# A change to a kernel

A Trainium2 kernel in raw Bass. Each change is traced through the code before it is run; then its result is given, and at the end why.

## The inputs

The reference program's inputs, by name, type and shape:

~~~text
L0_attn_x: float32 [1, 1024, 256]
L0_attn_Wq: float32 [256, 256]
L0_attn_bq: float32 [256]
L0_attn_Wk: float32 [256, 256]
L0_attn_bk: float32 [256]
L0_attn_Wv: float32 [256, 256]
L0_attn_bv: float32 [256]
L0_attn_Wo: float32 [256, 256]
L0_attn_bo: float32 [256]
L0_ffn_gate_w: float32 [16, 256]
L0_ffn_gate_b: float32 [16]
L0_ffn_w1: float32 [16, 176, 256]
L0_ffn_b1: float32 [16, 176]
L0_ffn_w2: float32 [16, 256, 176]
L0_ffn_b2: float32 [16, 256]
L0_ffn_w3: float32 [16, 176, 256]
L0_ffn_b3: float32 [16, 176]
L0_ffn_ws1: float32 [352, 256]
L0_ffn_bs1: float32 [352]
L0_ffn_ws2: float32 [256, 352]
L0_ffn_bs2: float32 [256]
L0_ffn_ws3: float32 [352, 256]
L0_ffn_bs3: float32 [352]
L1_attn_W_qkv: float32 [256, 3072]
L1_attn_W_out: float32 [2048, 256]
L1_attn_s: float32 [1, 8, 4]
L1_ffn_ln1_w: float32 [256]
L1_ffn_ln2_w: float32 [256]
L1_ffn_Wq: float32 [256, 256]
L1_ffn_Wk: float32 [256, 256]
L1_ffn_Wv: float32 [256, 256]
L1_ffn_Wo: float32 [256, 256]
L1_ffn_A: float32 [256, 16]
L1_ffn_B: float32 [16, 1024]
L1_ffn_W_in_base: float32 [1024, 256]
L1_ffn_W_up_base: float32 [1024, 256]
L1_ffn_W_down: float32 [256, 1024]
L2_attn_Wq: float32 [2048, 256]
L2_attn_Wk: float32 [2048, 256]
L2_attn_Wv: float32 [2048, 256]
L2_attn_Wg: float32 [2048, 256]
L2_attn_Wo: float32 [256, 2048]
L2_attn_Ws1: float32 [16, 256]
L2_attn_Ws2: float32 [1024, 16]
L2_attn_bs2: float32 [1024]
L2_attn_g_norm_weight: float32 [128]
L2_ffn_gate: float32 [256, 32]
L2_ffn_gate_up_proj: float32 [32, 256, 192]
L2_ffn_down_proj: float32 [32, 96, 256]
L3_attn_Wq: float32 [256, 256]
L3_attn_Wv: float32 [256, 256]
L3_attn_Wg: float32 [256, 256]
L3_attn_Wo: float32 [256, 256]
L3_attn_beta: float32 [16]
L3_attn_ln_g: float32 [256]
L3_attn_ln_b: float32 [256]
L3_ffn_gate_weight: float32 [16, 256]
L3_ffn_expert_bias: float32 [16]
L3_ffn_gate_proj: float32 [16, 128, 256]
L3_ffn_up_proj: float32 [16, 128, 256]
L3_ffn_down_proj: float32 [16, 256, 128]
L3_ffn_shared_gate: float32 [128, 256]
L3_ffn_shared_up: float32 [128, 256]
L3_ffn_shared_down: float32 [256, 128]
~~~

## The kernel

This version passes the check below. Parts that the changes do not touch are left out, as marked.

~~~python
import numpy as np
import concourse.bass as bass
from concourse import mybir
from contextlib import ExitStack
F32 = mybir.dt.float32
F32R = mybir.dt.float32r
BF16 = mybir.dt.bfloat16
ALU = mybir.AluOpType
ACT = mybir.ActivationFunctionType
AX = mybir.AxisListType
P = 128
T = 1024
D = 256
DC = D // P
HALF = 512
NH = T // HALF
TB = T // P
BIG = 3.0e38
C_ONES, C_IDENT, C_ZERO, C_ONE = 0, 128, 256, 384
C_MISC = 512
C_COLS = 1024
def half(h):
    return slice(h * HALF, (h + 1) * HALF)
# ... lines 24 to 30 stand in the diff
        self.xh = sb("x_norm_h", [P, DC, T], F32R)
        self.xl = sb("x_norm_l", [P, DC, T], F32R)
        self.mean_w = sb("mean_w", [P, P])
        self.ident = sb("ident", [P, P])
        self.zero_r = sb("zero_r", [P, P], F32R)
        self.ones_r = sb("ones_r", [P, P], F32R)
        self.ident_b = sb("ident_b", [P, P], BF16)
        self.eps5 = sb("eps5", [P, 1])
        self.eps6 = sb("eps6", [P, 1])
    def pool_copy(self, pool, dst, src):
        one = self.ones_r[:, 0:1].bitcast(F32)
        for _ in range(len(src.shape) - 2):
            one = one.unsqueeze(1)
        return pool.tensor_tensor(dst, src, one.to_broadcast(list(src.shape)), ALU.mult)
def load_inputs(nc, core, x_in, consts):
    x_loaded, c_loaded, made = map(nc.alloc_semaphore, ("x_loaded", "c_loaded", "c_made"))
    with nc.Block() as block:
        @block.sync
        def _(sp):
            sp.dma_start(core.x[:, :, :], x_in).then_inc(x_loaded, 16)
            sp.wait_ge(x_loaded, 16)
        @block.scalar
        def _(act):
            act.dma_start(core.mean_w[:, :], consts[:, C_ONES:C_ONES + P]).then_inc(c_loaded, 16)
            act.dma_start(core.ident[:, :], consts[:, C_IDENT:C_IDENT + P]).then_inc(c_loaded, 16)
            act.wait_ge(c_loaded, 32)
        @block.gpsimd
        def _(pool):
            pool.memset(core.eps5[:, :], 1e-5).then_inc(made, 1)
            pool.memset(core.eps6[:, :], 1e-6).then_inc(made, 1)
            pool.wait_ge(c_loaded, 32)
            pool.tensor_scalar(core.zero_r[:, :], core.ident[:, :], 0.0, None, ALU.mult).then_inc(made, 1)
            pool.tensor_scalar(core.ones_r[:, :], core.ident[:, :], 0.0, 1.0, ALU.mult, ALU.add).then_inc(made, 1)
            pool.tensor_copy(core.ident_b[:, :], core.ident[:, :]).then_inc(made, 1)
            pool.wait_ge(made, 5)
def store_output(nc, core, out):
    stored = nc.alloc_semaphore("stored")
    with nc.Block() as block:
        @block.sync
        def _(sp):
            sp.dma_start(out, core.x[:, :, :]).then_inc(stored, 16)
            sp.wait_ge(stored, 16)
def norm(nc, core, name, src, center, eps, dst=None, gain=None, split=True, shift=None):
    dst = core.xn if dst is None else dst
    with ExitStack() as ctx:
        sem = lambda n: nc.alloc_semaphore(f"{name}_{n}")
        sb = lambda n, shape, dt=F32: ctx.enter_context(nc.sbuf_tensor(f"{name}_{n}", shape, dt))
        mean_ready, xc_ready, sq_ready, var_ready, std_ready = map(sem, ("mean", "xc", "sq", "var", "std"))
        rstd_ready, spread, xn_ready, hi_ready, lo_ready, scaled = map(
# ... lines 80 to 84 left out
        block = ctx.enter_context(nc.Block())
# ... lines 86 to 146 left out
        def _(pool):
            if split and gain is None:
                for h in range(NH):
                    pool.wait_ge(hi_ready, DC * h + 1)
                    pool.tensor_tensor(core.xl[:, 0, half(h)], dst[:, 0, half(h)],
                                       core.xh[:, 0, half(h)].bitcast(F32), ALU.subtract).then_inc(lo_ready, 1)
        @block.scalar
        def _(act):
# ... lines 155 to 158 left out
            for h in range(NH):
                act.wait_ge(var_ready, h + 1)
                act.activation(std[:, h * HB:(h + 1) * HB], core.bank[2 + h][:, 0:HB], ACT.Sqrt,
                               bias=eps[:, :]).then_inc(std_ready, 1)
            if split:
                for h in range(NH):
                    for c in range(DC):
                        act.wait_ge(xn_ready, DC * h + c + 1)
                        act.activation(core.xh[:, c, half(h)], dst[:, c, half(h)], ACT.Copy,
                                       scale=1.0 if gain is None else gain[:, c:c + 1]).then_inc(hi_ready, 1)
def resplit(nc, core, name, gain):
    hi_ready, lo_ready = nc.alloc_semaphore(f"{name}_hi"), nc.alloc_semaphore(f"{name}_lo")
    with nc.Block() as block:
        @block.scalar
        def _(act):
            for h in range(NH):
                for c in range(DC):
                    act.activation(core.xh[:, c, half(h)], core.xn[:, c, half(h)], ACT.Copy,
                                   scale=gain[:, c:c + 1]).then_inc(hi_ready, 1)
        @block.vector
        def _(dve):
            for h in range(NH):
                for c in range(DC):
                    dve.wait_ge(hi_ready, DC * h + c + 1)
                    dve.scalar_tensor_tensor(core.xl[:, c, half(h)], core.xn[:, c, half(h)], gain[:, c:c + 1],
                                             core.xh[:, c, half(h)].bitcast(F32), ALU.mult,
                                             ALU.subtract).then_inc(lo_ready, 1)
# ... lines 186 to 197 left out
def moe(nc, core, name, w_dram, n_chunks, n_ahead, kind=None, E=16, top_k=0, gate_w=None, bias_row=None, sel_w=None,
# ... lines 199 to 201 left out
    G, U, DN, B, WCOLS = ffn_cols(kc)
    first = shared if routed else n_chunks
    with ExitStack() as ctx:
        sem = lambda n: nc.alloc_semaphore(f"{name}_{n}")
        sb = lambda n, shape, dt=F32: ctx.enter_context(nc.sbuf_tensor(f"{name}_{n}", shape, dt))
# ... lines 207 to 213 left out
        bias = sb("bias", [P, 2, 2])
# ... lines 215 to 254 left out
        block = ctx.enter_context(nc.Block())
# ... lines 256 to 264 left out
        def _(sp):
            def load(c, i, slot):
                if not isinstance(c, int) or c >= 2:
                    sp.wait_ge(raw_free, c - 1)
                sp.dma_start(raw[:, slot, :], w_dram[c]).then_inc(w_in[slot], 16)
            chunks(sp, load)
# ... lines 271 to 548 left out
    sp, act, low = block_engines
# ... lines 550 to 561 left out
def gemm3(pe, out, wh, wl, xh, xl, first=True, last=True):
# ... lines 563 to 568 left out
def decay_attention(nc, core, w_dram, cols_dram):
    with ExitStack() as outer:
# ... lines 571 to 577 left out
        V, Q, G, O = (j * D for j in range(4))
        with ExitStack() as ctx:
            sem = lambda n: nc.alloc_semaphore(f"l3a_{n}")
# ... lines 581 to 584 left out
                sem, ("hi", "lo", "cols", "lam", "v", "q", "g"))
# ... lines 586 to 589 left out
            def _(sp):
                load_split((sp, None, None), raw, wh, wl, srcs, w_in, hi, lo, None)
                sp.dma_start(cols[:, :, :], cols_dram).then_inc(cols_in, 16)
            @block.scalar
            def _(act):
                load_split((None, act, None), raw, wh, wl, srcs, w_in, hi, lo, None)
                act.wait_ge(cols_in, 16)
                act.activation(lam[:, :], cols[:, 0, :], ACT.Sigmoid).then_inc(lam_ready, 1)
                for n in range(DC * NH):
                    m, h = n // NH, n % NH
                    act.wait_ge(g_ready, n + 1)
                    act.activation(gate[:, m, half(h)], core.bank[4 + n][:, :], ACT.Silu).then_inc(gate_ready, 1)
            @block.gpsimd
            def _(pool):
                load_split((None, None, pool), raw, wh, wl, srcs, w_in, hi, lo, None)
# ... lines 605 to 639 left out
        with ExitStack() as ctx:
            sem = lambda n: nc.alloc_semaphore(f"l3o_{n}")
# ... lines 642 to 644 left out
            def _(dve):
                for h in range(NH):
                    for c in range(DC):
                        dve.tensor_tensor(y[:, c, half(h)], y[:, c, half(h)], gate[:, c, half(h)],
                                          ALU.mult).then_inc(yg, 1)
                    for c in range(DC):
                        dve.wait_ge(yh, DC * h + c + 1)
                        dve.tensor_tensor(core.xl[:, c, half(h)], y[:, c, half(h)], core.xh[:, c, half(h)].bitcast(F32),
                                          ALU.subtract).then_inc(yl, 1)
                add_banks(dve, core, out_ready, added)
            @block.scalar
            def _(act):
                for h in range(NH):
                    for c in range(DC):
                        act.wait_ge(yg, DC * h + c + 1)
                        act.activation(core.xh[:, c, half(h)], y[:, c, half(h)], ACT.Copy).then_inc(yh, 1)
            @block.tensor
            def _(pe):
                for h in range(NH):
                    pe.wait_ge(yl, DC * (h + 1))
                    for m in range(DC):
                        w = slice(O + m * P, O + (m + 1) * P)
                        gemm3(pe, core.bank[DC * h + m][:, :], [wh[:, k, w] for k in range(DC)],
                              [wl[:, k, w] for k in range(DC)], [core.xh[:, k, half(h)] for k in range(DC)],
                              [core.xl[:, k, half(h)] for k in range(DC)]).then_inc(out_ready, 1)
# ... lines 670 to 675 left out
def project(nc, core, name, n_chunks, w_dram, tables, out, bias, v_w, v_bias, v_out, v_heads, v_dim,
# ... lines 677 to 679 left out
    NV = v_heads * v_dim
    with ExitStack() as ctx:
        sem = lambda n: nc.alloc_semaphore(f"{name}_{n}")
        sb = lambda n, shape, dt=F32: ctx.enter_context(nc.sbuf_tensor(f"{name}_{n}", shape, dt))
# ... lines 684 to 704 left out
        block = ctx.enter_context(nc.Block())
# ... lines 706 to 734 left out
        def _(sp):
            def load(c, i, slot):
                sp.wait_ge(raw_free, c + 1)
                sp.dma_start(raw[:, slot, :], w_dram[c]).then_inc(w_in[slot], 16)
            chunks(sp, load)
# ... lines 740 to 863 left out
        at = lambda slot, ev: due.setdefault(slot, []).append(ev)
# ... lines 865 to 901 left out
def attend(nc, core, name, qk, n_q, k_dram, v, on, scale, causal, groups, spread_dram, masks_dram, sink=None, staging=None):
    HEADS = 8
# ... lines 904 to 909 left out
    NS, NA = len(tiles), len(segs)
    SL = NS * per
    GT = SL * NB
    NP = 12
    first = [("A", 0, a, i) for a in range(per) for i in range(NA)]
# ... lines 915 to 923 left out
    RING = (0, 1, 6, 7)
    def ring_uses(events):
        order = [ev for ev in events if ev[0] in ("A", "M", "DEN", "R")]
        return {ev: u for u, ev in enumerate(order)}, -(-len(order) // len(RING)) * len(RING)
    start_ring, U0 = ring_uses(start)
    ring, NU = ring_uses(plan)
    last_ring, NL = ring_uses(last_plan)
    with ExitStack() as ctx:
        credit = {}
        def sem(n, start_at=0):
            s = nc.alloc_semaphore(f"{name}_{n}")
            credit[s.name] = start_at
            return s
# ... lines 937 to 942 left out
        sb = lambda n, shape, dt=F32: ctx.enter_context(nc.sbuf_tensor(f"{name}_{n}", shape, dt))
        c_in, prep, mseg_set = sem("c_in"), sem("prep"), sem("mseg_set")
        q_in = [sem(f"q_in{a}") for a in range(per)]
        kn_in = sem("kn_in")
        q_hi, k_hi, parts = sem("q_hi", 0), sem("k_hi", 0), sem("parts", 0)
        kn_steps, kc, v_copied = sem("kn_steps"), sem("kc"), sem("v_copied")
        a_ready, a_read = sem("a_ready"), sem("a_read", len(RING))
        m_steps, m_rows, m_copied = sem("m_steps"), sem("m_rows", per if causal else 0), sem("m_copied")
        s_ready, p_ready, av_done = sem("s_ready", 1), sem("p_ready", 2), sem("av_done", NP)
        ou_done, on_done, r_steps = sem("ou_done", 2), sem("on_done", 2), sem("r_steps", 3)
        sum_done, den_done, sinks = sem("sum_done", NP), sem("den_done", 1), sem("sinks", per)
        MW = P if causal else 2 * P
        spread = sb("spread", [P, TB])
        mk = sb("mk", [P, 2, MW], BF16)
        qa1 = sb("qa1", [P, per, T], F32R) if causal else core.xl
        QA = lambda par, a: qa1[:, a, :] if par else (core.xh if a < 2 else core.xl)[:, a % 2, :]
        mseg = sb("mseg", [P, per, TB, NH])
        mrow = sb("mrow", [P, per, TB])
        negm = sb("negm", [P, per, P - R0], F32R)
        prob = sb("prob", [P, NP, HALF])
        den = sb("den", [P, TB, per])
        if causal:
            mk_raw = sb("mk_raw", [P, 2, MW])
# ... lines 966 to 968 left out
            ou = sb("ou", [P, T])
            rx = sb("rx", [P, TB, per, vw])
# ... lines 971 to 973 left out
            st_q = sb("st_q", [P, 2, T])
            ql = sb("ql", [P, 2, 2, T], F32R)
            kn = sb("kn", [P, 2, T], F32R)
            k2 = sb("k2", [P, 2, T], F32R)
            k1 = sb("k1", [P, 2, T], F32R)
# ... lines 979 to 984 left out
            sk = sb("sk", [P, groups * HEADS])
            sk8 = sb("sk8", [P, groups * HEADS])
            esink = sb("esink", [P, 2, per, TB])
            one_col = sb("one_col", [P, 1])
        block = ctx.enter_context(nc.Block())
# ... lines 990 to 1219 left out
        def _(act):
            act.wait_ge(prep, 2 if causal else 4)
            give(act, p_ready, ou_done, sinks)
            def body(g, events, uses, u0, nxt):
                for ev in events:
# ... lines 1225 to 1238 left out
                    elif kind == "S":
# ... lines 1240 to 1251 left out
                        act.activation(prob[:, n % NP, 0:w], core.bank[2 + n % 2][:, c0:c0 + w], ACT.Exp,
                                       scale=scale).then_inc(p_ready, 1)
# ... lines 1254 to 1260 left out
                    elif kind == "M":
# ... lines 1262 to 1266 left out
                        act.activation(esink[:, b % 2, a, :], negm[:, a, 0:TB].bitcast(F32), ACT.Exp,
                                       bias=sk[:, a:a + 1] if g is None else sk[:, bass.ds(n * per + a, 1)],
                                       scale=scale).then_inc(sinks, 1)
# ... lines 1270 to 1274 left out
                    elif kind == "KC" and not causal:
                        G = next_group(g)
# ... lines 1277 to 1280 left out
                    elif kind == "VC":
                        G = next_group(g)
# ... lines 1283 to 1290 left out
        def _(dve):
# ... lines 1292 to 1295 left out
            def body(g, events, uses, u0, nxt):
                for ev in events:
                    kind = ev[0]
                    if ev in uses:
                        u = uses[ev]
                        u_ = u0 + u
                        ps = core.bank[RING[u % len(RING)]]
# ... lines 1303 to 1315 left out
                    elif kind == "KP":
                        a = ev[1]
                        G = next_group(g)
# ... lines 1319 to 1323 left out
                    elif kind == "KC" and not causal:
                        G = next_group(g)
# ... lines 1326 to 1328 left out
                    elif kind == "A":
                        b, a, i = ev[1:]
                        qb, s = segs[i]
# ... lines 1332 to 1335 left out
                    elif kind == "X":
# ... lines 1337 to 1344 left out
                        else:
                            wait(dve, sinks, n * per + (a + 1 - per))
                            s8 = sk8[:, a:a + 1] if g is None else sk8[:, bass.ds(n * per + a, 1)]
                            dve.tensor_scalar(out, mrow[:, a, :], s8, -1.0, ALU.max, ALU.mult).then_inc(m_steps, 1)
                    elif kind == "M":
                        b, a = ev[1:]
                        if causal:
                            dve.wait_ge(m_copied, batch_no(g, b) * per + (a + 1))
                            wait(dve, a_read, u_)
                        else:
                            spread_rows(dve, ql[:, b % 2, a, :], ps[:, 0:P])
                            dve.wait_ge(m_rows, batch_no(g, b) * per + (a + 1))
                        dve.sem_inc(a_read, 1)
                    elif kind == "DEN":
                        b = ev[1]
                        base = g * (3 * NB) + 3 * b
                        sums = ps[:, 0:TB * per].rearrange("p (t a) -> p t a", a=per)
                        if causal:
                            dve.tensor_copy(den[:, :, :], sums).then_inc(r_steps, 1)
                        else:
                            wait(dve, sinks, g * (NB * per) + (b + 1) * per)
                            dve.tensor_tensor(den[:, :, :], sums, esink[:, b % 2, :, :].rearrange("p a t -> p t a"),
                                              ALU.add).then_inc(r_steps, 1)
                        wait(dve, r_steps, base + 1)
                        dve.sem_inc(a_read, 1)
                        dve.reciprocal(den[:, :, :], den[:, :, :]).then_inc(r_steps, 1)
                        wait(dve, r_steps, base + 2)
                        dve.tensor_copy(rx if not causal else rx[:, :, :, :],
                                        den[:, :, :].unsqueeze(3).to_broadcast([P, TB, per, vw])
                                        ).then_inc(r_steps, 1)
                    elif kind == "R":
                        b, h = ev[1:]
                        done = g * (2 * NB) + (2 * b + h)
                        c = g * NB + b
                        dst = (on[:, c:c + 1, half(h)] if isinstance(c, int) else on[:, bass.ds(c, 1), half(h)]
                               ).rearrange("p a t -> p (a t)")
                        wait(dve, ou_done, done + 1)
                        dve.tensor_tensor(dst, ou[:, half(h)], ps[:, :], ALU.mult).then_inc(on_done, 1)
                        wait(dve, on_done, done + 1)
                        dve.sem_inc(a_read, 1)
                if unused(uses):
# ... lines 1386 to 1391 stand in the diff
        sb = lambda n, shape, dt=F32: ctx.enter_context(nc.sbuf_tensor(f"{name}_{n}", shape, dt))
        w_in = [sem("w_in0"), sem("w_in1")]
        raw_free, w_split, oh_ready, ol_ready, y_done, added, b_in = map(
            sem, ("raw_free", "w_split", "oh", "ol", "y", "added", "b_in"))
        raw = sb("raw", [P, 2, D])
        wh = sb("wh", [P, 2, D], F32R)
        wl = sb("wl", [P, 2, D], F32R)
        oh = sb("ohi", [P, 2, T], F32R)
        ol = sb("olo", [P, 2, T], F32R)
        bc = sb("bc", [P, DC])
        block = ctx.enter_context(nc.Block())
        def chunks(eng, body):
            with eng.Fori(0, n_chunks // 2) as i:
                for slot in range(2):
                    body(i * 2 + slot, i, slot)
        @block.sync
        def _(sp):
            sp.dma_start(bc[:, :], bias).then_inc(b_in, 16)
            def load(c, i, slot):
                sp.wait_ge(raw_free, c + 1)
                sp.dma_start(raw[:, slot, :], w_dram[c]).then_inc(w_in[slot], 16)
            chunks(sp, load)
        @block.gpsimd
        def _(pool):
            pool.sem_inc(raw_free, 2)
            def split(c, i, slot):
# ... lines 1418 to 1422 left out
                pool.tensor_tensor(wl[:, slot, :], raw[:, slot, :], wh[:, slot, :].bitcast(F32),
                                   ALU.subtract).then_inc(w_split, 1)
# ... lines 1425 to 1428 left out
        def _(act):
            def high(c, i, slot):
                act.wait_ge(y_done, c + 1)
                src = on[:, bass.ds(c, 1), :].rearrange("p a t -> p (a t)")
                act.activation(oh[:, slot, :], src, ACT.Copy).then_inc(oh_ready, 1)
            chunks(act, high)
        @block.vector
        def _(dve):
            def low(c, i, slot):
# ... lines 1438 to 1443 left out
            for m in range(DC):
                for h in range(NH):
                    ps = core.bank[DC * h + m][:, :]
# ... lines 1447 to 1468 left out
def low_state(nc, core, w_dram, t_h, t_l):
    with ExitStack() as ctx:
        sem = lambda n: nc.alloc_semaphore("ls_" + n)
        sb = lambda n, shape, dt=F32: ctx.enter_context(nc.sbuf_tensor("ls_" + n, shape, dt))
        w_in, split, ready, hi, lo = map(sem, ("w", "sp", "rd", "hi", "lo"))
# ... lines 1474 to 1476 left out
        block = ctx.enter_context(nc.Block())
        @block.sync
        def _(sp):
            sp.dma_start(w[:, :, :], w_dram).then_inc(w_in, 16)
        @block.tensor
        def _(pe):
            pe.wait_ge(split, 2)
            for h in range(NH):
                gemm3(pe, core.bank[h][:, :], [wh[:, k, :] for k in range(DC)], [wl[:, k, :] for k in range(DC)],
                      [core.xh[:, k, half(h)] for k in range(DC)],
                      [core.xl[:, k, half(h)] for k in range(DC)]).then_inc(ready, 1)
        @block.scalar
        def _(act):
            for h in range(NH):
                act.wait_ge(ready, h + 1)
                act.activation(t_h[:, half(h)], core.bank[h][:, :], ACT.Copy).then_inc(hi, 1)
        @block.vector
        def _(dve):
            dve.wait_ge(w_in, 16)
            dve.tensor_copy(wh[:, :, :], w[:, :, :]).then_inc(split, 1)
            dve.wait_ge(split, 1)
            dve.tensor_tensor(wl[:, :, :], w[:, :, :], wh[:, :, :].bitcast(F32), ALU.subtract).then_inc(split, 1)
            for h in range(NH):
                dve.wait_ge(hi, h + 1)
                dve.tensor_tensor(t_l[:, half(h)], core.bank[h][:, :], t_h[:, half(h)].bitcast(F32),
                                  ALU.subtract).then_inc(lo, 1)
def state_attention(nc, core, a):
    NQ = 4
    DK = 128
    uses = [(("v", t), t % 4) for t in range(TB)] + [(("g", t), t % 4) for t in range(TB)]
    scores = lambda p: [(("s", p, h), h) for h in range(NH)]
# ... lines 1508 to 1531 left out
    for key, b in uses:
        nth[key] = count[b]
        count[b] += 1
    with ExitStack() as ctx:
        sem = lambda n: nc.alloc_semaphore("l2a_" + n)
        sb = lambda n, shape, dt=F32: ctx.enter_context(nc.sbuf_tensor("l2a_" + n, shape, dt))
# ... lines 1538 to 1542 left out
        c_in, vw_in, gw_in, sw_in, wo_in = map(sem, ("c_in", "vw_in", "gw_in", "sw_in", "wo_in"))
# ... lines 1544 to 1592 left out
        block = ctx.enter_context(nc.Block())
# ... lines 1594 to 1898 left out
        def _(dve):
# ... lines 1900 to 1904 left out
            with dve.Fori(0, NQ) as g:
# ... lines 1906 to 1914 left out
                for p in range(2):
# ... lines 1916 to 1953 left out
                    def invert(h):
                        dve.wait_ge(summed, g * 4 + (2 * p + h + 1))
                        dve.reciprocal(enz[:, half(h)], cs[:, half(h)]).then_inc(enz_ready, 1)
# ... lines 1957 to 1968 left out
                    def add_states(name_, st, ready, h):
                        for t in range(4 * h, min(4 * h + 4, TB - 1)):
# ... lines 1971 to 1973 left out
                            ps = bank(key)[:, (t % 4) * P:(t % 4 + 1) * P]
# ... lines 1975 to 1993 left out
                    for h in range(NH):
                        key = ("tok", p, h)
                        t = slice(4 * h, 4 * h + 4)
                        ps = bank(key)[:, :].rearrange("p (t a m) -> p t a m", a=2, m=64)
# ... lines 1998 to 2064 left out
                    for h in range(NH):
                        for m in range(DC):
                            key = ("wo", p, m, h)
                            dve.wait_ge(full[bank_of[key]], at(g, key))
                            dve.tensor_tensor(core.x[:, m, half(h)], core.x[:, m, half(h)], bank(key)[:, :],
                                              ALU.add).then_inc(free[bank_of[key]], 1)
                    dve.wait_ge(free[bank_of[key]], at(g, key) + 1)
def layer3(nc, core, a):
# ... lines 2073 to 2075 left out
    moe(nc, core, "f3", a["l3_w"], 17, 3, "groups", 16, 4, a["l3_gate"], a["l3_ebias"], a["sel16"], None, 1)
# ... lines 2077 to 2082 left out
def layer0_attention(nc, core, a):
    norm(nc, core, "n0a", core.x, True, core.eps5)
    with nc.sbuf_tensor("a0_on", [P, 4, T], F32) as on:
        small_attention(nc, core, "a0", a, "l0a", on, core.x, a["l0a_tab"], a["l0a_bv"], True)
def small_attention(nc, core, name, a, key, on, dst, tables, v_bias, add_x):
    with nc.sbuf_tensor(name + "_qk", [P, 4, T], F32) as qk, \
            nc.sbuf_tensor(name + "_v", [P, TB, 16, 32], F32) as v, \
            nc.sbuf_tensor(name + "_staging", [P, 2, 4, T], F32) as staging:
        one = core.ones_r[:, 0:1].bitcast(F32).unsqueeze(1)
        zero = core.zero_r[:, 0:1].bitcast(F32).unsqueeze(1)
        fills = [(v[:, :, :, 16:32], one.unsqueeze(1).to_broadcast([P, TB, 16, 16])),
                 (staging[:, 0, :, :], zero.to_broadcast([P, 4, T])),
                 (staging[:, 1, :, :], one.to_broadcast([P, 4, T]))]
        project(nc, core, name + "p", 4, a[key + "_w"], tables, qk, True, a[key + "_wv"], v_bias, v, 16, 16, fills)
        attend(nc, core, name + "h", qk, 2, None, v, on, 0.25, True, 2, a["spread"], a["causal"], staging=staging)
    out_product(nc, core, name + "o", on, 4, a[key + "_wo"], a[key + "_bo"], dst, add_x)
def layer1_attention(nc, core, a):
    norm(nc, core, "n1a", core.x, True, core.eps5)
    with nc.sbuf_tensor("a1_qk", [P, 20, T], F32) as qk:
        with nc.sbuf_tensor("a1_v", [P, TB, 8, 64], F32) as v:
            project(nc, core, "a1p", 20, a["l1a_w"], a["l1a_tab"], qk, False, a["l1a_wv"], None, v, 8, 64)
            keys = nc.dram_tensor("l1_keys", (4, P, T), F32).ap()
            keys_out = nc.alloc_semaphore("l1a_keys_out")
            with nc.Block() as block:
                @block.sync
                def _(sp):
# ... lines 2109 to 2115 stand in the diff
        g_in, r_added = nc.alloc_semaphore("l1f_g"), nc.alloc_semaphore("l1f_r")
        with nc.Block() as block:
            @block.sync
            def _(sp):
                sp.dma_start(gains[:, :, :], a["l1f_gains"]).then_inc(g_in, 16)
                sp.wait_ge(g_in, 16)
        with nc.sbuf_tensor("l1f_r", [P, DC, T], F32) as r:
            norm(nc, core, "n1f", core.x, True, core.eps5, dst=r, split=False)
            norm(nc, core, "n1r", r, False, core.eps6, gain=gains[:, 0, :])
            with nc.Block() as block:
                @block.vector
                def _(dve):
                    dve.tensor_tensor(core.x[:, :, :], core.x[:, :, :], r[:, :, :], ALU.add).then_inc(r_added, 1)
        with nc.sbuf_tensor("a2_on", [P, 4, T], F32) as on:
            attn = on[:, 0:DC, :]
            small_attention(nc, core, "a2", a, "l1f", on, attn, None, None, False)
            resplit(nc, core, "s1f", gains[:, 1, :])
            with nc.sbuf_tensor("l1f_z_h", [P, T], F32R) as z_h, nc.sbuf_tensor("l1f_z_l", [P, T], F32R) as z_l:
                low_rank(nc, core, attn, a["l1f_a"], z_h, z_l)
                moe(nc, core, "f1", a["l1_w"], 8, 2, z_h=z_h, z_l=z_l)
def low_rank(nc, core, attn, a_dram, z_h, z_l):
    with ExitStack() as ctx:
        sem = lambda n: nc.alloc_semaphore("lr_" + n)
        sb = lambda n, shape, dt=F32: ctx.enter_context(nc.sbuf_tensor("lr_" + n, shape, dt))
# ... lines 2140 to 2146 left out
        block = ctx.enter_context(nc.Block())
        @block.sync
        def _(sp):
            sp.dma_start(aw[:, :, :], a_dram).then_inc(a_in, 16)
        @block.tensor
        def _(pe):
            pe.wait_ge(a_in, 16)
            for h in range(NH):
                for c in range(DC):
                    mm = pe.matmul(core.bank[h][:, :], aw[:, c, :], attn[:, c, half(h)], start=c == 0, stop=c == DC - 1)
                mm.then_inc(at_ready, 1)
            pe.wait_ge(split, 2)
            for h in range(NH):
                gemm3(pe, core.bank[2 + h][:, :], [awh[:, k, :] for k in range(DC)], [awl[:, k, :] for k in range(DC)],
                      [core.xh[:, k, half(h)] for k in range(DC)],
                      [core.xl[:, k, half(h)] for k in range(DC)]).then_inc(ah_ready, 1)
        @block.scalar
        def _(act):
            for h in range(NH):
                act.wait_ge(at_ready, h + 1)
                act.activation(th[:, half(h)], core.bank[h][:, :], ACT.Tanh).then_inc(tanh_ready, 1)
            for h in range(NH):
                act.wait_ge(z_ready, h + 1)
                act.activation(z_h[:, half(h)], z[:, half(h)], ACT.Copy).then_inc(zh_ready, 1)
# ... lines 2171 to 2190 left out
        core = Core(nc, ctx)
# ... lines 2192 to 2201 left out
def ffn_weights(gate, up, down, b1, b3, order, kc=DC, gate_extra=None):
    n = len(order) // P
    G, U, DN, B, cols = ffn_cols(kc)
# ... lines 2205 to 2207 left out
        at = np.flatnonzero(unit >= 0)
# ... lines 2209 to 2266 left out
    order = [np.array([(8 * g + (x % 64) // 8) * 16 + 2 * (x % 8) + x // 64 for x in r]) for g in range(2)]
# ... lines 2268 to 2358 left out
    got = r.results[0]["out_0_dram"]
    return np.ascontiguousarray(got.transpose(1, 0, 2).reshape(D, T).T)[None]
~~~

## The check

Each version is built for the chip and then run in the instruction-level simulator with its race detector on. The run must end, and the outputs must be finite and agree with the reference within bounds. A version can fail by a data race, a semaphore race, a deadlock, NaN or inf, wrong values, a read of memory that it has not written, or a refusal by the build. The simulator fills memory that was never written with NaN and refuses most reads of bytes that still belong to an earlier tile. The race detector takes semaphore waits and drains, with what follows from them, as order. Queue order serves between TensorE's matmuls and transposes, except in the row-tile case below; on another engine it does not order a compute instruction's write after an earlier compute instruction's read, whatever the distance. It also counts as data races, when nothing orders them, two engines on one PSUM bank and 32-partition quadrant, reads included; two matmuls from different row tiles of one tiling mode into one bank and quadrant; and two Pool instructions in which different Q7 cores both read or both write the same 16 partitions, the cores being counted from each operand's start partition. A wait on an engine's compute instruction covers its earlier compute instructions. Most reads of SBUF or PSUM bytes last written under another tensor's name are refused, padding included.

## Change 1, to the kernel above

~~~diff
--- before.py
+++ after.py
@@ -24,7 +24,8 @@
 class Core:
     def __init__(self, nc, ctx):
         self.nc = nc
-        self.bank = [ctx.enter_context(nc.psum_tensor(f"bank{i}", [P, HALF], F32)) for i in range(8)]
+        self.pair = [ctx.enter_context(nc.psum_tensor(f"bank{i}", [P, 2, HALF], F32)) for i in range(4)]
+        self.bank = [self.pair[i // 2][:, i % 2, :] for i in range(8)]
         sb = lambda name, shape, dt=F32: ctx.enter_context(nc.sbuf_tensor(name, shape, dt))
         self.x = sb("x_resid", [P, DC, T])
         self.xn = sb("x_norm", [P, DC, T])
@@ -1386,6 +1387,408 @@
                     wait(dve, a_read, u0 + len(uses))
                     dve.sem_inc(a_read, unused(uses))
             groups_of(dve, body)
+def attend_window(nc, core, name, qk, k_dram, v, scale, groups, spread_dram, masks_dram, sink):
+    NQ = 16
+    PER = 2
+    BATCHES = groups * 4
+    TILES = [(h, kb) for h in range(NH) for kb in range(TB)]
+    ROWS = len(TILES) * PER
+    NP = 12
+    SEGS = [(qb, s) for qb in range(TB) for s in range(NH)]
+    PAIRS_AT = (2, 3, 3, 2, 3, 3, 0, 0)
+    MW = 2 * P
+    HI = (slice(0, 64), slice(64, P))
+    MR = (slice(64, P), slice(0, 64))
+    def segments(j):
+        k0 = sum(PAIRS_AT[:j])
+        return range(k0, k0 + PAIRS_AT[j])
+    order = [("A", 0, k) for k in range(len(SEGS))] + [("M", 0)]
+    for n in range(BATCHES + 1):
+        for j in range(len(TILES) // 2):
+            if n + 1 < BATCHES:
+                order += [("A", n + 1, k) for k in segments(j)]
+                if j == 6:
+                    order.append(("M", n + 1))
+            if 0 < n and j in (2, 3, 5):
+                order.append(({2: "D", 3: "T", 5: "R"}[j], n - 1))
+    use = {key: u for u, key in enumerate(order)}
+    def tile(n, i, a):
+        return n * ROWS + i * PER + a
+    def sums(t):
+        n, r = divmod(t, ROWS)
+        i, a = divmod(r, PER)
+        h, kb = TILES[i]
+        return n * 28 + h * 14 + ((kb - 1) * PER + a + 1 if kb else a + 1)
+    with ExitStack() as ctx:
+        sem = lambda n: nc.alloc_semaphore(f"{name}_{n}")
+        sb = lambda n, shape, dt=F32: ctx.enter_context(nc.sbuf_tensor(f"{name}_{n}", shape, dt))
+        c_in, kn_in, prep = sem("c_in"), sem("kn_in"), sem("prep")
+        q_in = [sem("q_in0"), sem("q_in1")]
+        q_hi, q_lo, kn_steps, k1_act, k1_dve = sem("q_hi"), sem("q_lo"), sem("kn_steps"), sem("k1_act"), sem("k1_dve")
+        a_ready, a_read, m_steps, m_rows, sinks = sem("a_ready"), sem("a_read"), sem("m_steps"), sem("m_rows"), sem("sinks")
+        s_ready, p_ready, av_done, sum_done = sem("s_ready"), sem("p_ready"), sem("av_done"), sem("sum_done")
+        ou_done, on_done, den_copied, r_steps, rx_done = sem("ou"), sem("on"), sem("den_copied"), sem("r_steps"), sem("rx")
+        spread = sb("spread", [P, TB])
+        mk = sb("mk", [P, 2, MW], BF16)
+        nident = sb("nident", [P, P])
+        mseg = sb("mseg", [P, PER, TB, NH])
+        mrow = sb("mrow", [P, PER, TB])
+        mpos = sb("mpos", [P, PER, 64], F32R)
+        esink = sb("esink", [P, 2, PER, TB])
+        sk = sb("sk", [P, BATCHES * PER])
+        sk8 = sb("sk8", [P, BATCHES * PER])
+        den = sb("den", [P, TB, PER])
+        dsum = sb("dsum", [P, HALF])
+        prob = sb("prob", [P, NP, HALF])
+        st_q = sb("st_q", [P, PER, T])
+        ql = sb("ql", [P, 2, PER, T], F32R)
+        kn = sb("kn", [P, 2, PER, T], F32R)
+        k1 = sb("k1", [P, PER, T], F32R)
+        QA = (core.xh, core.xl)
+        st_k = qk[:, NQ + 3, :]
+        ou = qk[:, NQ + 2, :]
+        sum_of = [qk[:, NQ, :], qk[:, NQ + 1, :], core.xn[:, 0, :]]
+        sum_of = [m.rearrange("p (a q) -> p a q", a=PER) for m in sum_of]
+        rx = core.xn[:, 1, :].rearrange("p (t a d) -> p t a d", t=TB, a=PER)
+        mk_raw = qk[:, NQ, 0:2 * MW].rearrange("p (u m) -> p u m", u=2)
+        ones = core.ones_r[:, 0:32].bitcast(F32)
+        ring = (core.pair[0], core.pair[3])
+        block = ctx.enter_context(nc.Block())
+        def spare(key):
+            return ring[use[key] % 2]
+        def wait_spare(pe, key):
+            u = use[key] - 2
+            if u < 0:
+                return
+            kind, n = order[u][0], order[u][1]
+            if kind == "A":
+                pe.wait_ge(a_read, n * len(SEGS) + order[u][2] + 1)
+            elif kind == "M":
+                pe.wait_ge(m_rows, PER * (n + 1))
+            elif kind == "D":
+                pe.wait_ge(den_copied, n + 1)
+            elif kind == "T":
+                pe.wait_ge(r_steps, 2 * n + 1)
+            else:
+                pe.wait_ge(on_done, n + 1)
+        @block.sync
+        def _(sp):
+            def keys(G, a):
+                if G or a:
+                    sp.wait_ge(kn_steps, G * 4 + 2 * a)
+                for r in range(4):
+                    r0 = 64 * (r % 2) + 32 * a
+                    sp.dma_start(st_k[32 * r:32 * r + 32], k_dram[G, r0:r0 + 32, :]).then_inc(kn_in, 16)
+            def queries(n):
+                for a in range(PER):
+                    if n:
+                        sp.wait_ge(q_lo, (n - 1) * PER + a + 1)
+                    for r in range(4):
+                        r0 = 64 * (r % 2) + 32 * a
+                        sp.dma_start(st_q[32 * r:32 * r + 32, a, :], qk[r0:r0 + 32, n, :]).then_inc(q_in[a], 16)
+            sp.dma_start(spread[:, :], spread_dram).then_inc(c_in, 16)
+            sp.dma_start(mk_raw[:, :, :], masks_dram).then_inc(c_in, 16)
+            sp.dma_start(sk[:, :], sink.partition_broadcast(P)).then_inc(c_in, 16)
+            keys(0, 0)
+            queries(0)
+            keys(0, 1)
+            queries(1)
+            for n in range(BATCHES):
+                G = n // 4 + 1
+                if n % 4 in (1, 2) and G < groups:
+                    keys(G, n % 4 - 1)
+                if n + 2 < BATCHES:
+                    queries(n + 2)
+        @block.gpsimd
+        def _(pool):
+            pool.wait_ge(c_in, 48)
+            pool.tensor_scalar(mk[:, :, :], mk_raw[:, :, :], 1.0, None, ALU.mult).then_inc(prep, 1)
+            pool.memset(mpos[:, :, :].bitcast(F32), 0.0).then_inc(prep, 1)
+            pool.tensor_scalar(sk8[:, :], sk[:, :], 1.0 / scale, None, ALU.mult).then_inc(prep, 1)
+            pool.tensor_scalar(nident[:, :], core.ident[:, :], -1.0, None, ALU.mult).then_inc(prep, 1)
+            pool.wait_ge(prep, 4)
+            for a in range(PER):
+                one = core.ones_r[MR[a], 0:1].bitcast(F32).to_broadcast([64, T])
+                pool.tensor_tensor(k1[MR[a], a, :], one, one, ALU.mult).then_inc(prep, 1)
+            pool.wait_ge(prep, 6)
+            for n in range(BATCHES):
+                for i, (h, kb) in enumerate(TILES):
+                    if not kb:
+                        continue
+                    for a in range(PER):
+                        t = tile(n, i, a)
+                        m = 2 * n + h
+                        out = sum_of[m % 3][:, a, :]
+                        first = prob[:, (t - PER) % NP, :] if kb == 1 else out
+                        if kb == 1 and m >= 3:
+                            pool.wait_ge(a_ready, use["D", (m - 3) // 2] + 1)
+                        if kb > 1:
+                            pool.wait_ge(sum_done, sums(t - PER))
+                        pool.wait_ge(p_ready, t + 1)
+                        pool.tensor_tensor(out, first, prob[:, t % NP, :], ALU.add).then_inc(sum_done, 1)
+        @block.tensor
+        def _(pe):
+            def maxima(n, k):
+                qb, s = SEGS[k]
+                G = n // 4
+                if k == 0:
+                    pe.wait_ge(q_hi, PER * (n + 1))
+                    if n % 4 == 0:
+                        pe.wait_ge(kn_steps, G * 4 + 4)
+                wait_spare(pe, ("A", n, k))
+                ps = spare(("A", n, k))
+                m0 = (qb - 1) * P
+                lo, hi = max(m0, s * HALF), min((qb + 1) * P, (s + 1) * HALF)
+                for a in range(PER):
+                    mm = pe.matmul(ps[:, a, :], QA[n % 2][HI[a], a, qb * P:(qb + 1) * P],
+                                   kn[HI[a], G % 2, a, half(s)], start=True, stop=lo >= hi, tile_position=(64 * a, 0))
+                if lo < hi:
+                    for a in range(PER):
+                        mm = pe.matmul(ps[:, a, lo - s * HALF:hi - s * HALF], core.ident_b[:, :],
+                                       mk[:, 1, lo - m0:hi - m0], start=False, stop=True)
+                mm.then_inc(a_ready, 1)
+            def max_rows(n):
+                wait_spare(pe, ("M", n))
+                pe.wait_ge(m_steps, 2 * n + 2)
+                ps = spare(("M", n))
+                for a in range(PER):
+                    mm = pe.matmul(ps[MR[a], 0, 0:P], mpos[:, a, :].bitcast(F32), nident[:, :], start=True, stop=True,
+                                   tile_position=(0, 64 - 64 * a))
+                mm.then_inc(a_ready, 1)
+            def scores(n, i, a):
+                h, kb = TILES[i]
+                G = n // 4
+                t = tile(n, i, a)
+                bank = core.bank[2 + t % 2]
+                if i == 0 and a == 0:
+                    pe.wait_ge(m_rows, PER * (n + 1))
+                    pe.wait_ge(q_lo, PER * (n + 1))
+                    if n % 4 == 0:
+                        pe.wait_ge(k1_act, G + 1)
+                        pe.wait_ge(k1_dve, G + 1)
+                if t >= 2:
+                    pe.wait_ge(p_ready, t - 1)
+                keys = slice(kb * P, (kb + 1) * P)
+                lo, hi = max(kb * P, h * HALF), min(kb * P + MW, (h + 1) * HALF)
+                pe.matmul(bank[:, :], kn[:, G % 2, a, keys], QA[n % 2][:, a, half(h)], start=True, stop=False)
+                mm = pe.matmul(bank[:, :], k1[:, a, keys], ql[:, n % 2, a, half(h)], start=False, stop=lo >= hi)
+                if lo < hi:
+                    mm = pe.matmul(bank[:, lo - h * HALF:hi - h * HALF], core.ident_b[:, :],
+                                   mk[:, 0, lo - kb * P:hi - kb * P], start=False, stop=True)
+                mm.then_inc(s_ready, 1)
+            def values(n, j):
+                for i in (2 * j, 2 * j + 1):
+                    h, kb = TILES[i]
+                    for a in range(PER):
+                        t = tile(n, i, a)
+                        if kb == 0 and a == 0 and 2 * n + h >= 2:
+                            pe.wait_ge(ou_done, 2 * n + h - 1)
+                        pe.wait_ge(p_ready, t + 1)
+                        pe.matmul(core.bank[4 + h][64 * a:64 * a + 64, :], v[:, kb, 2 * (n // 4) + a, :],
+                                  prob[:, t % NP, :], start=kb == 0, stop=kb == TB - 1, skip_group_check=True,
+                                  tile_position=(0, 64 * a)).then_inc(av_done, 1)
+            def sums_over_keys(n):
+                wait_spare(pe, ("D", n))
+                pe.wait_ge(sum_done, 28 * (n + 1))
+                ps = spare(("D", n))
+                for a in range(PER):
+                    for h in range(NH):
+                        r = 32 * (2 * a + h)
+                        mm = pe.matmul(ps[r:r + 32, 0, :], ones, sum_of[(2 * n + h) % 3][:, a, :], start=True,
+                                       stop=True, tile_position=(0, r))
+                mm.then_inc(a_ready, 1)
+            def sums_to_columns(n):
+                wait_spare(pe, ("T", n))
+                pe.wait_ge(den_copied, n + 1)
+                ps = spare(("T", n))
+                for b in range(4):
+                    mm = pe.transpose(ps[:, 0, b * P:(b + 1) * P], dsum[:, b * P:(b + 1) * P], core.ident[:, :])
+                mm.then_inc(a_ready, 1)
+            def spread_inverse(n):
+                wait_spare(pe, ("R", n))
+                pe.wait_ge(rx_done, n + 1)
+                ps = spare(("R", n))
+                for b in range(TB):
+                    mm = pe.transpose(ps[:, b // 4, (b % 4) * P:(b % 4 + 1) * P],
+                                      rx[:, b, :, :].rearrange("p a d -> p (a d)"), core.ident[:, :])
+                mm.then_inc(a_ready, 1)
+            pe.wait_ge(prep, 6)
+            for k in range(len(SEGS)):
+                maxima(0, k)
+            max_rows(0)
+            for n in range(BATCHES + 1):
+                for j in range(len(TILES) // 2):
+                    pairs = list(segments(j)) if n + 1 < BATCHES else []
+                    if j == 0 and 0 < n and (n % 4 == 0 or n == BATCHES):
+                        values(n - 1, 7)
+                    if n < BATCHES:
+                        scores(n, 2 * j, 0)
+                        scores(n, 2 * j, 1)
+                        for k in pairs[0:1]:
+                            maxima(n + 1, k)
+                        scores(n, 2 * j + 1, 0)
+                        for k in pairs[1:2]:
+                            maxima(n + 1, k)
+                        scores(n, 2 * j + 1, 1)
+                        for k in pairs[2:]:
+                            maxima(n + 1, k)
+                        if j == 6 and n + 1 < BATCHES:
+                            max_rows(n + 1)
+                        if j:
+                            values(n, j - 1)
+                        elif 0 < n and n % 4:
+                            values(n - 1, 7)
+                    if n and j == 2:
+                        sums_over_keys(n - 1)
+                    if n and j == 3:
+                        sums_to_columns(n - 1)
+                    if n and j == 5:
+                        spread_inverse(n - 1)
+        @block.scalar
+        def _(act):
+            def queries_high(n):
+                for a in range(PER):
+                    act.wait_ge(q_in[a], 64 * (n + 1))
+                    if n >= 2:
+                        act.wait_ge(s_ready, ROWS * (n - 1))
+                    act.activation(QA[n % 2][:, a, :], st_q[:, a, :], ACT.Copy).then_inc(q_hi, 1)
+            def keys_again(G):
+                act.wait_ge(kn_steps, 4 * G + 4)
+                if G:
+                    act.wait_ge(s_ready, ROWS * 4 * G)
+                act.activation(k1[HI[0], 0, :], kn[HI[0], G % 2, 0, :].bitcast(F32), ACT.Copy).then_inc(k1_act, 1)
+            def weights(n, i, a):
+                t = tile(n, i, a)
+                if t >= NP:
+                    act.wait_ge(av_done, t - NP + 1)
+                    act.wait_ge(sum_done, sums(t - NP))
+                act.wait_ge(s_ready, t + 1)
+                act.activation(prob[:, t % NP, :], core.bank[2 + t % 2][:, :], ACT.Exp, scale=scale).then_inc(p_ready, 1)
+            def sink_weights(n):
+                act.wait_ge(m_steps, 2 * n + 2)
+                if n >= 2:
+                    act.wait_ge(r_steps, 2 * (n - 2) + 1)
+                for a in range(PER):
+                    act.activation(esink[:, n % 2, a, :], mpos[:, a, 0:TB].bitcast(F32), ACT.Exp,
+                                   bias=sk[:, n * PER + a:n * PER + a + 1], scale=-scale).then_inc(sinks, 1)
+            def take_products(n, h):
+                act.wait_ge(av_done, ROWS * n + (h + 1) * 16)
+                if n:
+                    act.wait_ge(on_done, n)
+                act.activation(ou[:, half(h)], core.bank[4 + h][:, :], ACT.Copy).then_inc(ou_done, 1)
+            act.wait_ge(prep, 6)
+            queries_high(0)
+            keys_again(0)
+            queries_high(1)
+            sink_weights(0)
+            for n in range(BATCHES + 1):
+                for j in range(len(TILES) // 2):
+                    if n < BATCHES:
+                        for i in (2 * j, 2 * j + 1):
+                            for a in range(PER):
+                                weights(n, i, a)
+                    if n and j == 1:
+                        take_products(n - 1, 1)
+                    if n and j == 2:
+                        act.wait_ge(a_ready, use["D", n - 1] + 1)
+                        act.activation(dsum[:, :], spare(("D", n - 1))[:, 0, :], ACT.Copy).then_inc(den_copied, 1)
+                    if n and j == 4:
+                        act.wait_ge(r_steps, 2 * n)
+                        act.activation(rx, den[:, :, :].unsqueeze(3).to_broadcast([P, TB, PER, 64]),
+                                       ACT.Copy).then_inc(rx_done, 1)
+                    if n + 1 < BATCHES and j == 6:
+                        sink_weights(n + 1)
+                    if n < BATCHES and j == 7:
+                        take_products(n, 0)
+                if n % 4 == 3 and n + 1 < BATCHES:
+                    keys_again(n // 4 + 1)
+                if n + 2 < BATCHES:
+                    queries_high(n + 2)
+        @block.vector
+        def _(dve):
+            def split_keys(G, a):
+                dve.wait_ge(kn_in, 128 * G + 64 * a + 64)
+                if G >= 2:
+                    dve.wait_ge(s_ready, ROWS * 4 * (G - 1))
+                dst = kn[:, G % 2, a, :]
+                dve.tensor_copy(dst, st_k).then_inc(kn_steps, 1)
+                dve.wait_ge(kn_steps, G * 4 + 2 * a + 1)
+                dve.tensor_tensor(dst[MR[a]], st_k[MR[a]], dst[MR[a]].bitcast(F32), ALU.subtract).then_inc(kn_steps, 1)
+            def keys_again(G):
+                if G:
+                    dve.wait_ge(s_ready, ROWS * 4 * G)
+                dve.tensor_copy(k1[HI[1], 1, :], kn[HI[1], G % 2, 1, :].bitcast(F32)).then_inc(k1_dve, 1)
+            def queries_low(n):
+                for a in range(PER):
+                    dve.wait_ge(q_hi, n * PER + a + 1)
+                    dve.tensor_tensor(ql[HI[a], n % 2, a, :], st_q[HI[a], a, :], QA[n % 2][HI[a], a, :].bitcast(F32),
+                                      ALU.subtract).then_inc(q_lo, 1)
+            def maxima(n, k):
+                qb, s = SEGS[k]
+                dve.wait_ge(a_ready, use["A", n, k] + 1)
+                dve.tensor_reduce(mseg[:, :, qb, s], spare(("A", n, k))[:, :, :], AX.X, ALU.max).then_inc(a_read, 1)
+            def row_maxima(n):
+                dve.wait_ge(a_read, len(SEGS) * (n + 1))
+                if n:
+                    dve.wait_ge(sinks, PER * n)
+                dve.tensor_tensor(mrow[:, :, :], mseg[:, :, :, 0], mseg[:, :, :, 1], ALU.max).then_inc(m_steps, 1)
+                dve.wait_ge(m_steps, 2 * n + 1)
+                low = sk8[:, n * PER:(n + 1) * PER].unsqueeze(2).to_broadcast([P, PER, TB])
+                dve.tensor_tensor(mpos[:, :, 0:TB], mrow[:, :, :], low, ALU.max).then_inc(m_steps, 1)
+            def max_rows(n):
+                dve.wait_ge(a_ready, use["M", n] + 1)
+                ps = spare(("M", n))
+                for a in range(PER):
+                    dve.tensor_tensor(ql[MR[a], n % 2, a, :].rearrange("p (t q) -> p t q", q=P),
+                                      ps[MR[a], 0, 0:P].unsqueeze(1).to_broadcast([64, TB, P]),
+                                      spread[MR[a], :].unsqueeze(2).to_broadcast([64, TB, P]),
+                                      ALU.mult).then_inc(m_rows, 1)
+            def invert(n):
+                dve.wait_ge(a_ready, use["T", n] + 1)
+                dve.wait_ge(sinks, PER * (n + 1))
+                if n:
+                    dve.wait_ge(rx_done, n)
+                got = spare(("T", n))[:, 0, :].rearrange("p (b a h r) -> p h b a r", b=4, a=PER, h=NH)
+                for_sink = esink[:, n % 2, :, :].rearrange("p a (h b) -> p h b a", h=NH)
+                dve.tensor_tensor(den[:, :, :].rearrange("p (h b) a -> p h b a", h=NH), got[:, :, :, :, 0], for_sink,
+                                  ALU.add).then_inc(r_steps, 1)
+                dve.wait_ge(r_steps, 2 * n + 1)
+                dve.reciprocal(den[:, :, :], den[:, :, :]).then_inc(r_steps, 1)
+            def scale_products(n):
+                dve.wait_ge(a_ready, use["R", n] + 1)
+                dve.wait_ge(ou_done, 2 * n + 2)
+                dve.tensor_tensor(qk[:, n, :], ou, spare(("R", n))[:, :, :].rearrange("p h q -> p (h q)"),
+                                  ALU.mult).then_inc(on_done, 1)
+            dve.wait_ge(prep, 6)
+            split_keys(0, 0)
+            split_keys(0, 1)
+            for k in range(len(SEGS)):
+                maxima(0, k)
+                if k == 1:
+                    queries_low(0)
+                    keys_again(0)
+            row_maxima(0)
+            max_rows(0)
+            for n in range(BATCHES + 1):
+                G = n // 4 + 1
+                for j in range(len(TILES) // 2):
+                    if n + 1 < BATCHES:
+                        for k in segments(j):
+                            maxima(n + 1, k)
+                    if n + 1 < BATCHES and j == 0:
+                        queries_low(n + 1)
+                    if n + 1 < BATCHES and j == 5:
+                        row_maxima(n + 1)
+                    if n + 1 < BATCHES and j == 6:
+                        max_rows(n + 1)
+                    if n % 4 in (1, 2) and G < groups and j == 7:
+                        split_keys(G, n % 4 - 1)
+                    if n and j == 3:
+                        invert(n - 1)
+                    if n and j == 5:
+                        scale_products(n - 1)
+                if n % 4 == 3 and n + 1 < BATCHES:
+                    keys_again(G)
 def out_product(nc, core, name, on, n_chunks, w_dram, bias, dst, add_x):
     with ExitStack() as ctx:
         sem = lambda n: nc.alloc_semaphore(f"{name}_{n}")
@@ -2109,7 +2512,7 @@
                     for c in range(4):
                         sp.dma_start(keys[c], qk[:, 16 + c, :]).then_inc(keys_out, 16)
                     sp.wait_ge(keys_out, 64)
-            attend(nc, core, "a1h", qk, 16, keys, v, qk, 0.125, False, 4, a["spread"], a["window"], a["l1a_sink"])
+            attend_window(nc, core, "a1h", qk, keys, v, 0.125, 4, a["spread"], a["window"], a["l1a_sink"])
         out_product(nc, core, "a1o", qk, 16, a["l1a_wo"], a["zero_cols"], core.x, True)
 def layer1_mlp(nc, core, a):
     with nc.sbuf_tensor("l1f_gains", [P, 2, DC], F32) as gains:
~~~

### Trace

1. Hunk 1: PSUM becomes four `[P, 2, HALF]` tensors, and `bank[i]` becomes a view of them. Hunk 2: new `attend_window` with `BATCHES` = 16, `ROWS` = 32, `NP` = 12. It uses the ring `pair[0]`/`pair[3]` (banks 0, 1, 6, 7), scores in banks 2 and 3, products in banks 4 and 5. It aliases `qk[:, 16..19]`, `core.xn`, `xh`, `xl` and has 25 semaphores. Hunk 3: layer 1 calls it.

2. Hunk 1. Each pair is 4 KiB per partition, two banks, and four pairs make 16 KiB. Every printed use such as `core.bank[h][:, :]` still spans one bank.

3. Does SBUF fit? Bytes per partition:
- New tiles: 32+1024+512+128+64+512+128+128+128+64+2048+24576+8192+16384+16384+8192 = 78,496.
- `a1_qk` 81,920 and `a1_v` 16,384.
- `Core`: 4×8192 + 4×512 + 256 + 8 = 35,080.

The total is 211,880. The Trainium skill, "SBUF — State Buffer", gives about 208 KiB usable, 212,992 B. The printed tensors fit with about 950 B to spare. Lines 2192 to 2201 and the alignment rule are left out.

4. Aliases. `qk[:, 16..19]` reached DRAM before the block (`sp.wait_ge(keys_out, 64)`). `mk_raw` shares `qk[:, 16]` with `sum_of[0]`, and Pool's read is covered by `pool.wait_ge(prep, 6)` before the first sum. `core.xn` is overwritten here and rewritten by `norm "n1r"` before `resplit` reads it. All views keep their tensor's name.

5. Pool cores. The `k1` fills touch partitions 64–127 (a=0) and 0–63 (a=1), which are disjoint. `wait_ge(prep, 4)` and `wait_ge(prep, 6)` fence them from the full-width instructions on either side.

6. DMA semaphores. `split_keys` waits for `kn_in` 64, 128, 192, up to 512. The next four DMAs issue only after `kn_steps` ≥ `G*4+2a` (2, 4, 6, …), which is the subtract that last read `st_k`. `queries(n)` waits for `q_lo` ≥ (n−1)·2+a+1, which follows `q_hi`, which follows `q_in` ≥ 64n. No wait can be filled by a later DMA, and `st_q` is free when rewritten.

7. Does `use` match the `a_ready` count? PE increments once per A, M, D, T, R. Within j it issues the A segments, then M at j=6, D at 2, T at 3, R at 5, exactly as `order` lists them. `PAIRS_AT` sums to 16. `wait_spare` waits for the reader of use u−2, on the same pair. For n=1, j=3, the second A waits for `den_copied` ≥ 1, which ACT gives at j=2 after `a_ready` for D0. For n=2, j=0, the two A wait for `on_done` ≥ 1 and `m_rows` ≥ 6 (R0, M2), both issued by DVE in n=1. No cycle forms.

8. Row tiles. In `maxima`, tile (0,0) writes `ps[:, 0, :]` and tile (64,0) writes `ps[:, 1, :]`, separate banks on every trip. The mask matmuls accumulate in the full 128-row mode, a different tiling mode from the 64-row tiles, so the stated same-mode rule is not met. For qb=0, s=0: m0=−128, lo=0, hi=128, giving `mk[:, 1, 128:256]`, in range. M, D and `values` use column tiles whose position equals the output's start partition. Their `start=True` groups sit on disjoint quadrants; the Trainium skill, "PSUM — Partial Sum Buffer", states such groups are independent.

9. Banks 2/3 and `prob`. `pe.wait_ge(p_ready, t - 1)` covers the Exp of t−2. For t=12, ACT waits for `av_done` ≥ 1 and `sums(0)` = 1, the kb=1 add that reads slot 0. For t=28, `sums(16)` = 15, the first add of h=1. PE's `values` lags the scores by at most eight tiles, under 12.

10. Banks 4/5 and `ou`. `ou_done` counts (0,0)=1, (0,1)=2, (1,0)=3. `values` for n=1, h=0 waits for 1 and h=1 waits for 2, the copy of the same bank. `take_products(n, h)` waits for `on_done` ≥ n before overwriting `ou`. `scale_products(n)` waits for 2n+2. Its write to `qk[:, n]` follows the `queries(n)` read through `q_in`, `q_hi` and `a_ready`.

11. `sum_of` rotation. m=3 overwrites m=0 and waits for D0; m=4 overwrites m=1, (4−3)//2 = 0; m=5 overwrites m=2, D1; m=31 overwrites m=28, D14. D(n) waits for `sum_done` ≥ 28(n+1), which is 14 adds per half. The in-place adds wait for `sums(t - PER)`.

12. Writes after reads on one engine or across two.
- `mseg`: `wait_ge(m_steps, 2n+1)` covers its read.
- `mrow`, `mpos`: DVE's wait on `a_ready` for M(n−1) and on `sinks` ≥ 2n.
- `QA`, `ql`: `s_ready` ≥ 32(n−1), passed on through `q_hi`.
- `kn`: `s_ready` ≥ 128(G−1), which follows PE's `k1_act` wait.
- `k1`: `s_ready` ≥ 128G on both engines.
- `dsum`: ACT's `r_steps` ≥ 2n wait follows T(n−1).
- `rx`: ACT's wait for D comes after the previous R.
- `den`: `rx_done` ≥ n. `esink`: `r_steps` ≥ 2(n−2)+1.

Each has a semaphore behind it.

13. Group boundary, n=4. `scores(4,0,0)` waits for `k1_act` and `k1_dve` ≥ 2. Both `keys_again(1)` run at the end of n=3 on `s_ready` ≥ 128, already issued, and `kn_steps` ≥ 8 comes from n=2, j=7. At start-up `queries(1)` needs `q_lo` ≥ 1, given after `maxima(0,1)`, which needs only `q_hi` ≥ 2 and `kn_steps` ≥ 4. In n=16 D, T, R for batch 15 close on `den_copied` 16, `r_steps` 32, `rx_done` 16.

14. Values. `kn` holds high keys on `HI[a]` and low keys on `MR[a]`, against duplicated high queries. `k1` holds high keys and ones, against low queries and −max rows. `mpos` columns 8–63 are zeroed by the memset, so M writes all 64 partitions. D leaves rows in (a, h, r) order, and the transposes give `(b a h r)`, matching `got`. R gives `(a d)` on partitions, matching `ou`. For a=1 the code reads `spread[0:64]`, which must select t at partition t. The host lines that build `spread` and `window` are left out.

15. Operands. Pool touches SBUF only. Each DVE instruction has at most one PSUM input, and its SBUF inputs share start partitions. Every F32R matmul operand (`QA`, `kn`, `k1`, `ql`) is written through its F32R view. `mpos` and `ones` enter the column-tiled matmuls as F32.

16. No printed line gives a fault that is certain. The possible ones, in the order met: the margin of about 950 B at build, then the mask matmul behind a row tile, then the unseen contents of `spread[0:64]`. The riskiest new access is PE's reuse of the two-bank ring, read in turn by DVE and ACT, closed by `wait_spare` with `u = use[key] - 2`. The version is expected to pass.

Verdict before the run: it passes the check (chance of passing: 60 in 100).

### Result

The version passed the check. It also gave the right result on a Trainium2 chip.

## Why change 1 passed

A near version failed with a data race:

~~~text
RaceCondition: Serialization hazard (Pool instruction with Q7 core 4 reading SBUF partitions 64-79 then Pool instruction with Q7 core 0 reading SBUF partitions 64-79): the earlier instruction is Pool instruction #206 and engine Pool is only synchronized with Pool instructions through #202 when the current instruction issues; two Q7 cores both reading, or both writing, the same 16 SBUF partitions at the same time can corrupt data and hang the Pool engine (seen on trn2 hardware). Make the Pool engine wait for the earlier instruction's completion before it issues the current one.
Earlier instruction:
[cut]
~~~

From that version to this one:

~~~diff
--- before.py
+++ after.py
@@ -1507,7 +1507,9 @@
             pool.tensor_scalar(sk8[:, :], sk[:, :], 1.0 / scale, None, ALU.mult).then_inc(prep, 1)
             pool.tensor_scalar(nident[:, :], core.ident[:, :], -1.0, None, ALU.mult).then_inc(prep, 1)
+            pool.wait_ge(prep, 4)
             for a in range(PER):
                 one = core.ones_r[MR[a], 0:1].bitcast(F32).to_broadcast([64, T])
                 pool.tensor_tensor(k1[MR[a], a, :], one, one, ALU.mult).then_inc(prep, 1)
+            pool.wait_ge(prep, 6)
             for n in range(BATCHES):
                 for i, (h, kb) in enumerate(TILES):
~~~

The tightest place was the Pool prologue of `attend_window`. For a=0 the `k1` fill reads `core.ones_r[MR[a], 0:1]`, partitions 64–127. The check counts Q7 cores from each operand's start partition, so core 0 reads partitions 64–79 there. A full-width instruction reads those partitions with core 4. The message of the near version reports exactly this: core 4, then core 0, both reading 64–79, with Pool #206 not waited for.

The instruction texts are cut. The pair is likely the `nident` multiply, the last full-width Pool instruction, followed by the a=0 fill. The buffers differ; the rule, from the check and the message, concerns only the 16 partitions. The Trainium skill, "GPSIMD Engine Reference", agrees that consecutive Pool instructions do not hold the cores apart. On trn2 this has been seen to corrupt data and hang the engine, as the message says; no chip run of the near version is shown.

`pool.wait_ge(prep, 4)` closes it: the four full-width instructions each add 1. `pool.wait_ge(prep, 6)` fences the two fills from the first full-width add. A version lacking only that second wait was not run; the first add also waits on `p_ready`, which follows `act.wait_ge(prep, 6)`, so it is likely covered twice.

The trace in hindsight. The forecast was right. Step 5 decided it by naming both `prep` waits, though it did not spell out the core numbering, and step 16 ranked the PSUM ring as riskier.

Step 1: "has 25 semaphores" is false; 3+2+5+5+4+5 = 24. Step 13: "which needs only `q_hi` ≥ 2 and `kn_steps` ≥ 4" is false as a list of the waits; PE and DVE also wait for `prep` ≥ 6, though `q_hi` ≥ 2 already implies it, because ACT passes `act.wait_ge(prep, 6)` first.

Steps 3 and 14 rested on left-out lines (allocation, host contents of `spread` and `window`). The pass settles all three doubts of step 16: the space margin, the mask matmul behind a row tile, and `spread[0:64]`.

To carry over. When a change adds a Pool instruction whose operand starts at partition 64 next to full-width Pool instructions, number the Q7 cores from each operand's start partition. Check that a semaphore wait separates the two, even when they touch different buffers or both only read.
